# A change to a kernel

A Trainium2 kernel in raw Bass. Each change is traced through the code before it is run; then its result is given, and at the end why.

## The inputs

The reference program's inputs, by name, type and shape:

~~~text
x: float32 [16, 128, 256]
ctx_2048: float32 [16, 128, 256]
L0_attn_wq: float32 [256, 256]
L0_attn_wk: float32 [256, 256]
L0_attn_wv: float32 [256, 256]
L0_attn_wo: float32 [256, 256]
L0_attn_bern_u: float32 [1, 16]
L0_ffn_router_w: float32 [32, 256]
L0_ffn_e_bias: float32 [32]
L0_ffn_W_gate: float32 [32, 256, 128]
L0_ffn_W_up: float32 [32, 256, 128]
L0_ffn_W_down: float32 [32, 128, 256]
L0_ffn_shared_gate: float32 [256, 256]
L0_ffn_shared_up: float32 [256, 256]
L0_ffn_shared_down: float32 [256, 256]
L1_attn_W_key: float32 [64, 256]
L1_attn_W_value: float32 [64, 256]
L1_attn_W_output: float32 [256, 64]
L1_attn_W_shift: float32 [256, 256]
L1_attn_gate: float32 [256]
L1_attn_time_decay: float32 [64]
L1_attn_time_first: float32 [64]
L1_attn_ln_gamma: float32 [256]
L1_attn_ln_beta: float32 [256]
L1_ffn_router_w: float32 [256, 8]
L1_ffn_gate_up_w: float32 [8, 256, 256]
L1_ffn_down_w: float32 [8, 128, 256]
L1_ffn_shared_gate_w: float32 [256, 128]
L1_ffn_shared_up_w: float32 [256, 128]
L1_ffn_shared_down_w: float32 [128, 256]
~~~

## The kernel

This version passes the check below. Parts that the changes do not touch are left out, as marked.

~~~python
from contextlib import ExitStack
import concourse.bass as bass
from concourse import mybir
F32 = mybir.dt.float32
I32 = mybir.dt.int32
U32 = mybir.dt.uint32
ALU = mybir.AluOpType
ACT = mybir.ActivationFunctionType
AX = mybir.AxisListType
NB, T, D = 16, 128, 256
KT = D // 128
EPS = 1e-5
# ... lines 13 to 18 left out
HX = 8
# ... lines 20 to 24 left out
                      ("back_to1", 32), ("tile", 39), ("tile_row", 39)):
# ... lines 26 to 59 left out
EX0, TOP0, GROUPS, TOPG = 32, 4, 8, 3
# ... lines 61 to 68 left out
EX1, TOP1, I1 = 8, 2, 128
# ... lines 70 to 72 left out
ROWS1 = EX1 * REGION1 + (EX1 - 1) * T
ROW1 = D + 1
def await_count(eng, sem, count):
    if isinstance(count, int) and count <= 0:
        return
    eng.wait_ge(sem, count)
# ... lines 79 to 87 left out
    def did(self, ins):
        ins.then_inc(self.sem, 1)
        self.n += 1
    def sync(self, eng, but=0):
        await_count(eng, self.sem, self.base + self.n - but)
def buffer_uses(n, past=0):
    return lambda k, m: (n - k + past) // m + 1
def pipeline(eng, step, head, unroll, last_phase, count=None, per_step=0, total=NB,
             past=0, per_turn=None, begun=0, between=None):
# ... lines 97 to 114 left out
        count.base, count.n = base + turns * n0, 0
# ... lines 116 to 119 left out
def decoder_kernel(nc, A, out):
    with ExitStack() as ctx:
# ... lines 122 to 125 left out
        bank = ctx.enter_context(nc.psum_tensor("bank", [128, 8, 512], F32))
        x_sb = keep("x_sb", [128, NB, D])
        moments = keep("moments", [128, NB, 2])
        mean_var = keep("mean_var", [128, 2, 2])
        zero_eps = keep("zero_eps", [128, 2])
        rstd = keep("rstd", [128, NB])
# ... lines 132 to 134 left out
        def table(name, rows=128):
            at, width = CONST_AT[name]
            return const[0:rows, at:at + width]
# ... lines 138 to 141 left out
        rstd_ready = sem("rstd_ready")
        x_ready = sem("x_ready")
# ... lines 144 to 150 stand in the diff
        c_q1 = keep("c_q1", [128, 2, 2, D])
        c_rm = keep("c_rm", [128, 2, 2])
# ... lines 153 to 166 left out
        cross = {k: [sem(f"c_{k}{i}") for i in range(m)] for k, m in (("ctx_in", 2), ("vT_in", 2))}
        cross |= {k: sem(f"c_{k}") for k in (
# ... lines 169 to 244 left out
        RG = 4
# ... lines 246 to 252 left out
        r_top = sb("r_top", [128, RG, 8])
# ... lines 254 to 262 left out
        both = sb("both", [128, NB * ROW + GB * TOP0 * D])
# ... lines 264 to 284 left out
        slots_zero, y_zero, y_used = sem("slots_zero"), sem("y_zero"), sem("y_used")
        back_zero, back_to_ready, d_to_ready = sem("back_zero"), sem("back_to_ready"), sem("d_to_ready")
# ... lines 287 to 320 left out
        (f_loaded, f_pe, f_h_ready, f_hT_in_psum, f_hT_ready, f_shift_in_psum, f_xs_ready, f_var_ready,
         f_rstd_ready, f_z_ready, f_zT_in_psum, f_zT_ready, f_kv_in_psum, f_k_ready, f_wkvx_ready,
         f_state_ready, f_out_in_psum, f_gate_exp, f_setup) = (sem(x) for x in (
             "f_loaded", "f_pe", "f_h_ready", "f_hT_in_psum", "f_hT_ready", "f_shift_in_psum",
             "f_xs_ready", "f_var_ready", "f_rstd_ready", "f_z_ready", "f_zT_in_psum", "f_zT_ready",
             "f_kv_in_psum", "f_k_ready", "f_wkvx_ready", "f_state_ready", "f_out_in_psum", "f_gate_exp",
# ... lines 327 to 340 stand in the diff
        l_hot = spare[:, 128:192].rearrange("p (a b c) -> p a b c", a=RG, b=TOP1)
        l_t = spare[:, 192:256].rearrange("p (a b c) -> p a b c", a=RG, b=TOP1)
        l_over = spare[:, 256:384].rearrange("p (a b) -> p a b", a=EX1)
        l_past = spare[:, 384:696].rearrange("p (a b) -> p a b", a=TILES1)
        l_of = spare[:, 696:774].rearrange("p (a b) -> p a b", a=2)
        l_chosen = spare[:, 774:806].rearrange("p (a b) -> p a b", a=RG)
        l_seen = sb("l_seen", [128, EX1])
        l_all = sb("l_all", [128, EX1])
        l_slot = sb("l_slot", [128, NB, TOP1], U32)
# ... lines 350 to 352 left out
        rows1 = both[:, 0:NB * TOP1 * ROW1].rearrange("p (b k d) -> p b k d", b=NB, k=TOP1)
        o_y = both[:, 0:NB * TOP1 * D].rearrange("p (b k d) -> p b k d", b=NB, k=TOP1)
        l_sig = m_sig[:, :, :].rearrange("p a b -> p (a b)")
        l_hid = [r_t[:, :, :, :].rearrange("p a b c -> p (a b c)"), m_wdn[:, :, :].rearrange("p a b -> p (a b)")]
# ... lines 357 to 362 left out
        xp1_dram = nc.dram_tensor("xp1_dram", (ROWS1, ROW1), F32).ap()
# ... lines 364 to 374 left out
        def stats(dve, count, b, ready=None, way=0):
# ... lines 376 to 379 left out
        def stats_part(dve, count, b, part, ready=None, way=0):
# ... lines 381 to 389 left out
        def pool_rstd(pool, b, done, stats_of=None, ready=None):
            await_count(pool, stats_of or stats_ready, done + b + 1)
# ... lines 392 to 476 left out
        def attn_scalar(act):
            nc.scalar.preload_act_table_set("natural_log_exp_and_others")
            count = act_chain
            def step(n, u, uses):
# ... lines 481 to 499 left out
                if live(n, 3):
                    act.wait_ge(a_s_shifted, n - 2)
                    nc.scalar.activation(a_p[:, p1], a_p[:, p1], ACT.Exp,
                                         scale=HD0 ** -0.5).then_inc(a_p_ready, 1)
# ... lines 504 to 507 left out
                if live(n, 5):
# ... lines 509 to 512 left out
                    nc.scalar.activation(a_inv[:, :], a_inv[:, :], ACT.Exp,
                                         scale=-1.0).then_inc(a_inv_ready, 1)
            pipeline(act, step, 8, 4, 5, count, 1)
        def attn_vector(dve):
            count = dve_chain
            def step(n, u, uses):
# ... lines 519 to 610 left out
                if live(n, 6):
                    dve.wait_ge(x_ready, n - 5)
# ... lines 613 to 631 left out
        def attn_gpsimd(pool):
            for q in range(4):
                pool.wait_ge(stats_ready, 4 * q + 4)
                nc.gpsimd.tensor_tensor(rstd[:, 4 * q:4 * q + 4], moments[:, 4 * q:4 * q + 4, 1],
                                        minus_half[:, 0:1].to_broadcast([128, 4]),
                                        ALU.pow).then_inc(rstd_ready, 4)
        def parity_rows(par, j):
            return 32 * j + (16 if par == 0 else 0)
# ... lines 640 to 646 stand in the diff
            for half in range(2):
                for j in range(4):
# ... lines 649 to 655 left out
        def cross0_tensor(pe, done):
            S = cross
            def scores(t, par):
                pe.wait_ge(S["k_ready"], 2 * t + 1 + par)
                pe.wait_ge(S["qm_ready"], 2 * t + 1 + par)
                for mh in range(2):
                    for j in range(4):
                        if mh == 0:
                            if par == 0 and j < 2:
                                await_count(pe, S["max_ready"], HX * (t - 1) + 7 + j)
                            elif par == 0:
                                if t == 2 and j == 3:
                                    pe.wait_ge(S["mx_ready"], 1)
                                await_count(pe, S["e_ready"], HX * (t - 3) + 5 + j - 2)
                            elif j < 3:
                                await_count(pe, S["max_ready"], HX * t + 2 + j)
                            else:
                                await_count(pe, S["e_ready"], HX * (t - 2) + 1)
# ... lines 674 to 680 left out
            def scores_T(t, par):
# ... lines 682 to 684 left out
                for half in range(2):
                    for j in range(4):
                        if half == 0:
                            if par == 0 and j < 2:
                                await_count(pe, S["e_ready"], HX * (b - 1) + 7 + j)
                            elif par == 0 and j == 2:
                                await_count(pe, S["mx_ready"], min(t, NB))
                            elif par == 0:
                                await_count(pe, S["max_ready"], min(HX * t + 1, HX * NB))
                            elif j < 3:
                                await_count(pe, S["e_ready"], HX * b + 2 + j)
                            else:
                                await_count(pe, S["max_ready"], min(HX * t + 5, HX * NB))
# ... lines 698 to 704 left out
            def maxima(t):
                pe.wait_ge(S["max_ready"], HX * t + HX)
# ... lines 707 to 741 left out
        def exps(act, b, c, banks, par, scale):
            for j in range(4):
                act.wait_ge(cross["sT_in_psum"], HX * c + 4 * par + j + 1)
                if j == 0:
                    await_count(act, cross["pv_done"], c - 1)
                nc.scalar.activation(c_e[:, b % 2, par, j, :], bank[:, banks[j], :], ACT.Exp,
                                     scale=scale).then_inc(cross["e_ready"], 1)
# ... lines 749 to 836 left out
        def cross0_gpsimd(pool, rdone):
            S = cross
            for t in range(NB + 5):
                if 1 <= t <= NB:
                    pool.wait_ge(S["mx_ready"], t)
                    pool.wait_ge(S["qm_ready"], 2 * t)
                    await_count(pool, S["sT_in_psum"], HX * (t - 2))
                    nc.gpsimd.tensor_tensor(
                        c_q1[:, (t - 1) % 2].rearrange("p o m -> p (o m)"),
                        c_qm[:, (t - 1) % 2].rearrange("p o m -> p (o m)"), c_mx[:, :],
                        ALU.subtract).then_inc(S["q1_ready"], 1)
# ... lines 848 to 855 left out
                if t == 1:
                    pool.wait_ge(x_ready, NB)
                    nc.gpsimd.memset(g_y[:, :, :, :], 0.0).then_inc(y_zero, 1)
                    nc.gpsimd.tensor_copy(rows[:, :, D + TOP0:D + 2 * TOP0],
                                          table("back_to").rearrange("p (b k) -> p b k", k=TOP0)
                                          ).then_inc(back_to_ready, 1)
# ... lines 862 to 870 left out
        def cross0_sync(sp):
            for t in range(NB + 1):
# ... lines 873 to 876 left out
                if t == 1:
                    sp.wait_ge(x_ready, NB)
# ... lines 879 to 886 left out
        def cross1_tensor(pe, done):
            S = cross
            def scores_T(t, par):
# ... lines 890 to 892 left out
                    pe.wait_ge(S["unit_ready"], 3 * b + 3)
# ... lines 894 to 912 stand in the diff
                            head_rows(c_qn[:, b % 2, par, :], j), start=True, stop=True,
# ... lines 914 to 916 left out
            pe.wait_ge(f_xs_ready, NB)
# ... lines 918 to 933 stand in the diff
                        pe.wait_ge(x_ready, done)
# ... lines 935 to 973 stand in the diff
                    p1 = (t - 1) % 2
                    dve.wait_ge(S["inv_norm"], t)
                    await_count(dve, S["sT_in_psum"], HX * (NB + t - 2) if t >= 3 else 0)
# ... lines 977 to 982 left out
                if t < NB:
                    dve.wait_ge(S["ss_in_psum"], t + 1)
                    await_count(dve, S["unit_ready"], 3 * t)
                    nc.vector.tensor_scalar(c_ss[:, :], bank[:, ring1(t, 4), :], 1e-24, None,
                                            ALU.max).then_inc(S["ss_ready"], 1)
# ... lines 988 to 996 stand in the diff
                    nc.gpsimd.tensor_tensor(c_sq[:, D:2 * D], c_ctx[:, t % 2, :], c_ctx[:, t % 2, :],
# ... lines 998 to 1002 left out
                if 4 <= t < NB + 4:
# ... lines 1004 to 1011 stand in the diff
                    load_context(sp, t, NB + t, (cross["unit_ready"], 3 * (t - 1)))
                if t >= 1:
                    load_contextT(sp, t - 1, NB + t - 1)
        def shared_tensor(pe, done):
            def step(n, u, uses):
# ... lines 1017 to 1044 left out
                if live(n, 2):
                    pe.wait_ge(m_hidT_ready, n - 1)
                    await_count(pe, x_ready, done + n - 2)
# ... lines 1048 to 1055 left out
                    nc.tensor.matmul(rank, table("before"), r_chosen[:, :, :], start=True, stop=False)
# ... lines 1057 to 1062 left out
            pe.wait_ge(cross["att_ready"], NB)
# ... lines 1064 to 1066 left out
        def shared_scalar(act, done):
            def step(n, u, uses):
                if live(n, 1):
                    act.wait_ge(m_gu_in_psum, n)
                    await_count(act, m_hid_ready, n - 2)
                    nc.scalar.activation(m_sig[:, (u - 1) % 2, :], bank[:, SGU[(u - 1) % 2], 0:SH0],
                                         ACT.Sigmoid).then_inc(m_sig_ready, 1)
# ... lines 1074 to 1092 left out
        def shared_vector(dve, done):
# ... lines 1094 to 1159 left out
            def slots(n, uses):
                dve.wait_ge(m_rank_in_psum, uses(RG, RG))
                rank_of = bank[:, 5, 0:RG * EX0].rearrange("p (b e) -> p b e", e=EX0)
                rank, slot, over = (x[:, :, :] for x in r_k)
# ... lines 1164 to 1209 left out
        def dispatch_gpsimd(pool):
            pool.wait_ge(slots_zero, 16 * 6)
            pool.wait_ge(back_to_ready, 1)
            for b in range(NB):
# ... lines 1214 to 1216 left out
                for k in range(TOP0):
                    pool.indirect_dma_start(
                        out=xp_dram, out_offset=bass.IndirectOffsetOnAxis(ap=m_slot[:, b, k:k + 1], axis=0),
                        in_=rows[:, b, :], in_offset=None, bounds_check=SLOTS - 1,
                        oob_is_err=False).then_inc(rows_sent, 16)
# ... lines 1222 to 1306 left out
        def expert_gpsimd(pool):
            pool.wait_ge(back_zero, 16 * NB)
            for e in range(EX0):
                pool.wait_ge(d_to_ready, e + 1)
                pool.wait_ge(d_y_ready, e + 1)
                pool.indirect_dma_start(
                    out=back_dram, out_offset=bass.IndirectOffsetOnAxis(ap=d_to[:, e % 4:e % 4 + 1], axis=0),
                    in_=d_y[:, e % 2, :], in_offset=None, bounds_check=TOP0 * NB * T - 1,
                    oob_is_err=False).then_inc(y_stored[e % 2], 16)
# ... lines 1316 to 1382 left out
        def shift_scalar(act, done):
            count = act_chain
            def step(n, u, uses):
                p0, p1 = u % 2, (u - 1) % 2
                if live(n, 4):
# ... lines 1388 to 1390 left out
                    count.did(nc.scalar.activation(e, bank[0:NS, KV[p0], 0:T], ACT.Exp, bias=f_bias[:, 2:3],
                                                   scale=-1.0))
# ... lines 1393 to 1424 left out
        def shift_vector(dve, done, rdone):
            count = dve_chain
            def step(n, u, uses):
# ... lines 1428 to 1474 left out
                if live(n, 5) and not live(n, 0):
                    dve.wait_ge(x_ready, done + n - 4)
                    stats(dve, count, n - 5)
                if live(n, 0):
                    dve.wait_ge(y_in[u % GB], 16 * uses(0, GB))
                    beside = live(n, 5)
                    for k in range(TOP0):
# ... lines 1482 to 1487 left out
                        else:
                            ins.then_inc(y_used, 1)
                        if beside and k < 3:
                            if k == 0:
                                dve.wait_ge(x_ready, done + n - 4)
# ... lines 1493 to 1495 left out
                    dve.wait_ge(y_used, n + 1)
# ... lines 1497 to 1512 left out
        def shift_gpsimd(pool, done, rdone):
            for n in range(NB + 5):
# ... lines 1515 to 1520 left out
                if live(n, 5):
                    pool_rstd(pool, n - 5, rdone)
                if live(n, 0):
# ... lines 1524 to 1543 stand in the diff
                                 l_chosen[:, b:b + 1, :].to_broadcast([128, RG - 1 - b, EX1]),
                                 start=False, stop=False)
            nc.tensor.matmul(l_ranks, ones, l_seen[:, :].unsqueeze(1).to_broadcast([128, RG, EX1]),
                             start=False, stop=True).then_inc(l_rank_in_psum, 1)
        def count_rows(pe):
            pe.wait_ge(l_seen_ready, 1)
            nc.tensor.matmul(l_totals, ones, l_seen[:, :], start=True, stop=True).then_inc(l_rank_in_psum, 1)
        def shared_gate_up(pe, g):
            pe.wait_ge(l_hT_ready, RG * g + RG)
            await_count(pe, l_hid_ready, g)
            for half in range(2):
                for t in range(KT):
                    mm = nc.tensor.matmul(bank[:, half, :], wgu[:, EX1, t, half * I1:half * I1 + I1],
                                          l_hT[:, t, RG * g:RG * g + RG, :], start=(t == 0), stop=(t == KT - 1))
            mm.then_inc(l_gu_in_psum, 1)
        def shared_down(pe, g, done):
            pe.wait_ge(l_hid_ready, g + 1)
            for q in range(2 * g, 2 * g + 2):
                await_count(pe, x_ready, done + 2 * q)
                for i in range(2):
                    b = 2 * (q % 2) + i
# ... lines 1565 to 1586 stand in the diff
                           ).then_inc(l_hT_ready, 1)
# ... lines 1588 to 1623 stand in the diff
            nc.vector.tensor_scalar(l_h[:, r % 2, :], x_sb[:, r, :], moments[:, r, 0:1], rstd[:, r:r + 1],
                                    ALU.subtract, ALU.mult).then_inc(l_h_ready, 1)
        def top_picks(dve, g):
            count = dve_chain
            dve.wait_ge(l_logit_ready, RG * g + RG)
            await_count(dve, l_prob_ready, g)
            logit = l_logit[:, g % 2]
            for b in range(RG):
                ins = nc.vector.max(r_top[:, b, :], logit[:, b, :])
                if b < RG - 1:
                    count.did(ins)
            ins.then_inc(l_top_ready, 1)
            count.sync(dve)
            dve.wait_ge(l_top_ready, g + 1)
            for b in range(RG):
                if b == 0:
                    hold(dve)
                count.did(nc.vector.max_index(r_topi[:, b, :], r_top[:, b, :], logit[:, b, :]))
            count.sync(dve)
            count.did(nc.vector.tensor_copy(l_pick[:, :, :], r_topi[:, :, 0:TOP1]))
            count.sync(dve)
            await_count(dve, l_rank_in_psum, g)
            count.did(nc.vector.tensor_tensor(
                l_hot[:, :, :, :], table("iota32")[:, 0:EX1].unsqueeze(1).unsqueeze(2).to_broadcast([128, RG, TOP1, EX1]),
                l_pick[:, :, :].unsqueeze(3).to_broadcast([128, RG, TOP1, EX1]), ALU.is_equal))
            count.sync(dve)
            nc.vector.tensor_tensor(l_chosen[:, :, :], l_hot[:, :, 0, :], l_hot[:, :, 1, :],
                                    ALU.add).then_inc(l_hot_ready, 1)
# ... lines 1652 to 1665 stand in the diff
            count.did(nc.vector.tensor_tensor(
                l_t[:, :, :, :], l_hot[:, :, :, :], l_ranks.unsqueeze(2).to_broadcast([128, RG, TOP1, EX1]),
                ALU.mult))
            count.sync(dve)
            count.did(nc.vector.tensor_reduce(l_rank[:, :, :], l_t[:, :, :, :], AX.X, ALU.add))
            count.did(nc.vector.tensor_reduce(l_all[:, :], l_chosen[:, :, :].rearrange("p b e -> p e b"), AX.X,
                                              ALU.add))
            count.sync(dve)
            nc.vector.scalar_tensor_tensor(
                l_slot[:, RG * g:RG * g + RG, :], l_pick[:, :, :], float(REGION1), l_rank[:, :, :],
                ALU.mult, ALU.add).then_inc(l_slot_ready, 1)
            ins = nc.vector.tensor_tensor(l_seen[:, :], l_seen[:, :], l_all[:, :], ALU.add)
            if RG * g + RG < NB:
                count.did(ins)
                count.sync(dve)
                dve.wait_ge(l_slot_ready, g + 1)
            else:
                ins.then_inc(l_seen_ready, 1)
        def shared_hidden(dve, g):
            count = dve_chain
            dve.wait_ge(l_sig_ready, g + 1)
            await_count(dve, l_out_in_psum, 2 * (g - 1))
            count.did(nc.vector.tensor_tensor(l_sig[:, :], bank[:, 0, :], l_sig[:, :], ALU.mult))
            count.sync(dve)
            nc.vector.tensor_tensor(l_hid[g % 2], bank[:, 1, :], l_sig[:, :], ALU.mult).then_inc(l_hid_ready, 1)
        def shared_add(dve, q):
            dve.wait_ge(l_out_in_psum, q + 1)
# ... lines 1693 to 1718 stand in the diff
            def seq(ins):
                count.did(ins)
                count.sync(dve)
            dve.wait_ge(l_rank_in_psum, NB // RG + 1)
            stt(l_fill[:, :], table("iota32")[:, 0:EX1], float(REGION1), l_totals, ALU.mult, ALU.add
                ).then_inc(l_plan_ready, 1)
            seq(tt(l_over[:, :, :], l_totals.unsqueeze(2).to_broadcast([128, EX1, NB]),
                   table("tile_row")[:, 0:NB].unsqueeze(1).to_broadcast([128, EX1, NB]), ALU.is_gt))
            seq(nc.vector.tensor_reduce(l_tiles[:, 0, :], l_over[:, :, :], AX.X, ALU.add))
            seq(nc.vector.tensor_tensor_scan(l_tiles[:, 1, :], ones[:, 0:EX1], l_tiles[:, 0, :], 0.0,
                                             ALU.mult, ALU.add))
            seq(tt(l_past[:, :, :], table("tile").unsqueeze(2).to_broadcast([128, TILES1, EX1]),
                   l_tiles[:, 1, :].unsqueeze(1).to_broadcast([128, TILES1, EX1]), ALU.is_ge))
            seq(nc.vector.tensor_reduce(l_of[:, 0, :], l_past[:, :, :], AX.X, ALU.add))
            nc.vector.tensor_copy(l_expert[:, :], l_of[:, 0, :]).then_inc(l_plan_ready, 1)
            seq(tt(l_past[:, :, :], l_past[:, :, :],
                   l_tiles[:, 0, :].unsqueeze(1).to_broadcast([128, TILES1, EX1]), ALU.mult))
            seq(nc.vector.tensor_reduce(l_of[:, 1, :], l_past[:, :, :], AX.X, ALU.add))
            seq(stt(l_of[:, 1, :], l_of[:, 1, :], -float(T), table("tile_row"), ALU.mult, ALU.add))
            stt(l_row[:, :], l_of[:, 0, :], float(REGION1), l_of[:, 1, :], ALU.mult, ALU.add
                ).then_inc(l_plan_ready, 1)
# ... lines 1740 to 1775 left out
        def tile_scalar(act):
            for n in range(TILES1 + 3):
# ... lines 1778 to 1783 left out
                if live(n, 1, TILES1):
                    act.wait_ge(d_gu_in_psum, c)
                    act.wait_ge(d_hid_ready, c - 2)
                    nc.scalar.activation(t_sig[:, (c - 1) % 2, :], bank[:, 6 + (c - 1) % 2, 0:I1],
                                         ACT.Sigmoid).then_inc(d_sig_ready, 1)
# ... lines 1789 to 1818 left out
        def combine_vector(dve, done):
            dve.wait_ge(x_ready, done)
            for q in range(NB // 2):
                dve.wait_ge(ring_in[q], 32 * EX0 // RING + 16)
                for k in range(TOP1):
                    if k:
                        dve_chain.sync(dve)
                    ins = nc.vector.tensor_tensor(x_sb[:, 2 * q:2 * q + 2, :], o_y[:, 2 * q:2 * q + 2, k, :],
                                                  x_sb[:, 2 * q:2 * q + 2, :], ALU.add)
# ... lines 1828 to 1847 stand in the diff
                pool.wait_ge(d_y_ready, EX0 + n + 1)
                if n >= 4:
                    pool.wait_ge(t_sent[n % 4], 16 * (n // 4))
                pool.indirect_dma_start(
                    out=back1_dram, out_offset=bass.IndirectOffsetOnAxis(ap=t_to[:, n % YBUF:n % YBUF + 1], axis=0),
                    in_=t_y[:, n % YBUF, :], in_offset=None, bounds_check=TOP1 * NB * T - 1,
                    oob_is_err=False).then_inc(t_sent[n % 4], 16)
        def moe1_sync(sp):
            sp.wait_ge(l_plan_ready, 1)
            for e in range(EX1):
                first = sp.value_load(l_fill[0:1, e:e + 1], min_val=0, max_val=EX1 * REGION1)
                sp.dma_start(xp1_dram[bass.ds(first, T), :],
                             xp1_dram[EX1 * REGION1:EX1 * REGION1 + T, :]).then_inc(l_loaded, 16)
            sp.wait_ge(l_loaded, 16 * (6 + EX1))
            sp.wait_ge(l_sent, 16 * NB * TOP1)
            sp.wait_ge(l_plan_ready, 3)
            for n in range(TILES1):
# ... lines 1865 to 1868 left out
                sp.dma_start(d_x[:, c % XBUF, 0:ROW1],
                             xp1_dram[bass.ds(first, T), :]).then_inc(d_x_in[c % XBUF], 16)
# ... lines 1871 to 1876 left out
            for q in range(NB // 2):
                sp.wait_ge(x_ready, 6 * NB + 2 * q + 2)
                sp.dma_start(out[2 * q:2 * q + 2].rearrange("b t d -> t b d"),
                             x_sb[:, 2 * q:2 * q + 2, :]).then_inc(out_stored, 16)
# ... lines 1881 to 1883 left out
        def load_router_inputs(sp):
# ... lines 1885 to 1887 left out
            sp.dma_start(m_bias[:, :], A["e_bias"].to_broadcast([128, EX0])).then_inc(m_w_loaded, 16)
        def zero_slots(sp):
# ... lines 1890 to 1894 left out
            sp.dma_start(xp1_dram[EX1 * REGION1:ROWS1, :].rearrange("(p r) d -> p (r d)", p=128),
                         zero[:, 0:(EX1 - 1) * ROW1]).then_inc(slots_zero, 16)
# ... lines 1897 to 1899 left out
        def load_back(sp, b):
# ... lines 1901 to 1903 left out
            await_count(sp, y_used, b - GB + 1)
            sp.dma_start(g_y[:, b % GB], back_dram[:, :].rearrange("(k b p) d -> b p k d", k=TOP0, b=NB)[b]
                         ).then_inc(y_in[b % GB], 16)
        def load_shift_inputs(sp):
# ... lines 1908 to 1910 left out
            sp.dma_start(f_gate[:, 0, :], A["gate"].to_broadcast([128, D])).then_inc(f_loaded, 16)
# ... lines 1912 to 1916 left out
        def _(pe):
            attn_tensor(pe)
            cross0_tensor(pe, NB)
            shared_tensor(pe, 2 * NB)
# ... lines 1921 to 1927 stand in the diff
            attn_scalar(act)
            cross0_scalar(act)
            shared_scalar(act, 2 * NB)
# ... lines 1931 to 1937 stand in the diff
            attn_vector(dve)
            cross0_vector(dve, NB)
            shared_vector(dve, 2 * NB)
# ... lines 1941 to 1947 stand in the diff
        def _(pool):
# ... lines 1949 to 1963 left out
            dispatch_gpsimd(pool)
# ... lines 1965 to 1971 stand in the diff
            sp.dma_start(const[:, :], A["const"]).then_inc(const_loaded, 16)
# ... lines 1973 to 1976 left out
            sp.dma_start(bern[:, 0, :], A["bern_u"].to_broadcast([NK0, H0])).then_inc(w_loaded, 16)
# ... lines 1978 to 1986 left out
            sp.dma_start(l_wr[:, :, :], A["router1"].rearrange("(t p) o -> p t o", p=128)
                         ).then_inc(l_loaded, 16)
            for t in range(KT):
                sp.dma_start(wgu[:, 0:EX1, t, :],
                             A["gate_up"][:, t * 128:(t + 1) * 128, :].rearrange("e p i -> p e i")
                             ).then_inc(l_loaded, 16)
            sp.dma_start(wgu[:, EX1], A["shared1_gu"].rearrange("(t p) i -> p t i", p=128)
                         ).then_inc(l_loaded, 16)
            sp.dma_start(wdn[:, 0:EX1, :], A["down"].rearrange("e p o -> p e o")).then_inc(l_loaded, 16)
            sp.dma_start(wdn[:, EX1, :], A["shared1_down"]).then_inc(l_loaded, 16)
# ... lines 1997 to 2039 left out
~~~

## The check

Each version is built for the chip and then run in the instruction-level simulator with its race detector on. The run must end, and the outputs must be finite and agree with the reference within bounds. A version can fail by a data race, a semaphore race, a deadlock, NaN or inf, wrong values, a read of memory that it has not written, or a refusal by the build. The simulator fills memory that was never written with NaN and refuses most reads of bytes that still belong to an earlier tile. The race detector takes semaphore waits and drains, with what follows from them, as order. Queue order serves between TensorE's matmuls and transposes, except in the row-tile case below; on another engine it does not order a compute instruction's write after an earlier compute instruction's read, whatever the distance. It also counts as data races, when nothing orders them, two engines on one PSUM bank and 32-partition quadrant, reads included; two matmuls from different row tiles of one tiling mode into one bank and quadrant; and two Pool instructions in which different Q7 cores both read or both write the same 16 partitions, the cores being counted from each operand's start partition. A wait on an engine's compute instruction covers its earlier compute instructions. Most reads of SBUF or PSUM bytes last written under another tensor's name are refused, padding included.

## Change 1, to the kernel above

~~~diff
--- before.py
+++ after.py
@@ -144,7 +144,7 @@
         out_stored = sem("out_stored")
         dve_chain, act_chain = Count(sem("dve_done")), Count(sem("act_done"))
         RING0 = (4, 5, 6, 7, 1, 2, 3)
-        RING1 = (7, 0, 1, 2, 5, 3, 6)
+        RING1 = (7, 0, 1, 2, 5, 6)
         c_ctx = keep("c_ctx", [128, 2, D])
         c_k = keep("c_k", [128, 4, 2, D])
         c_qm = keep("c_qm", [128, 2, 2, D])
@@ -327,14 +327,14 @@
              "f_setup"))
         l_wr = sb("l_wr", [128, KT, EX1])
         XT, HIDT = (3, 4), (5, 2)
-        l_ranks = bank[:, 5, 0:RG * EX1].rearrange("p (b e) -> p b e", e=EX1)
-        l_totals = bank[:, 5, RG * EX1:RG * EX1 + EX1]
+        l_ranks = bank[:, 3, D + 32:D + 32 + RG * EX1].rearrange("p (b e) -> p b e", e=EX1)
+        l_totals = bank[:, 3, D + 16:D + 16 + EX1]
         l_h = m_hc
         l_hT = h_all[:, :, :].rearrange("p (t b) c -> p t (b c)", t=KT).rearrange("p t (b c) -> p t b c", b=NB)
         spare = c_max[:, :, :, :, :].rearrange("p a b c d -> p (a b c d)")
         l_logit = spare[:, 0:64].rearrange("p (a b c) -> p a b c", a=2, b=RG)
         l_prob = spare[:, 64:72].rearrange("p (b c) -> p b c", b=RG)
-        l_scale = spare[:, 72:88].rearrange("p (a b c) -> p a b c", a=2, b=RG)
+        l_scale = spare[:, 72:80].rearrange("p (b c) -> p b c", b=RG)
         l_pick = spare[:, 88:96].rearrange("p (b c) -> p b c", b=RG)
         l_rank = spare[:, 96:104].rearrange("p (b c) -> p b c", b=RG)
         l_tiles = spare[:, 104:120].rearrange("p (a b) -> p a b", a=2)
@@ -640,7 +640,7 @@
         def ring0(t, slot):
             return RING0[(17 * t + slot) % 7]
         def ring1(t, slot):
-            return RING1[(9 * t + slot) % 7]
+            return RING1[(9 * t + slot) % 6]
         def head_rows(ap, j):
             return ap[32 * j:32 * j + 32]
         def weigh(pe, b, par, den, pv):
@@ -894,19 +894,16 @@
                 for half in range(2):
                     for j in range(4):
                         if half == 0:
-                            if par == 0 and j < 2:
-                                if b:
-                                    pe.wait_ge(S["e_ready"], HX * (c - 1) + 3 + j)
-                            elif par == 0 and j == 2:
+                            if par == 0 and j == 1:
                                 pe.wait_ge(S["ss_ready"], min(t, NB))
                             elif par == 0:
                                 if b:
-                                    pe.wait_ge(S["e_ready"], HX * (c - 1) + 5)
-                            elif j < 2:
+                                    pe.wait_ge(S["e_ready"], HX * (c - 1) + (4 if j == 0 else 3 + j))
+                            elif j == 0:
                                 if b:
-                                    pe.wait_ge(S["e_ready"], HX * (c - 1) + 7 + j)
+                                    pe.wait_ge(S["e_ready"], HX * (c - 1) + 8)
                             else:
-                                pe.wait_ge(S["e_ready"], HX * c + 1 + j - 2)
+                                pe.wait_ge(S["e_ready"], HX * c + j)
                         mm = nc.tensor.matmul(
                             bank[:, ring1(t, 5 * par + j), half * D:half * D + D],
                             head_rows(c_kn[:, b % 2, half * 128:half * 128 + 128], j),
@@ -918,16 +915,19 @@
             pe.wait_ge(f_wkvx_ready, NB)
             pe.wait_ge(f_hT_ready, 2 * NB)
             pe.wait_ge(f_zT_ready, NB)
-            for t in range(NB + 3):
+            pe.wait_ge(l_loaded, 16 * 6)
+            for t in range(NB + 12):
+                if 7 <= t < NB + 7:
+                    turn_rows(pe, t - 7)
                 if 2 <= t < NB + 2:
                     scores_T(t, 0)
                 if t < NB:
                     pe.wait_ge(S["sq_ready"], t + 1)
                     if t >= 3:
-                        pe.wait_ge(S["e_ready"], HX * (NB + t - 3) + 6)
+                        pe.wait_ge(S["e_ready"], HX * (NB + t - 3) + 7)
                     nc.tensor.matmul(bank[:, ring1(t, 4), :], table("group_ones"), c_sq[:, :],
                                      start=True, stop=True).then_inc(S["ss_in_psum"], 1)
-                if t >= 3:
+                if 3 <= t < NB + 3:
                     pe.wait_ge(S["vT_ready"], 2 * (NB + t - 2))
                     pe.wait_ge(S["e_ready"], HX * (NB + t - 3) + 4)
                     if t == 3:
@@ -935,39 +935,64 @@
                     pe.wait_ge(S["att_ready"], NB + t - 3)
                     weigh(pe, t - 3, 0, 0, 4)
                     weigh(pe, t - 3, 0, 1, 4)
+                if t >= NB + 3 and (t - NB - 3) % 2 == 0 and t < NB + 11:
+                    shared_gate_up(pe, (t - NB - 3) // 2)
+                if 7 <= t < NB + 7:
+                    route_logits(pe, t - 7)
                 if 2 <= t < NB + 2:
                     scores_T(t, 1)
-                if t >= 3:
+                if t >= 12 and t % RG == 0 and t < NB + 12:
+                    rank_rows(pe, t // RG - 3)
+                if 3 <= t < NB + 3:
                     pe.wait_ge(S["e_ready"], HX * (NB + t - 3) + 8)
                     weigh(pe, t - 3, 1, 0, 4)
                     weigh(pe, t - 3, 1, 1, 4).then_inc(S["pv_done"], 1)
+                if t == NB + 9:
+                    count_rows(pe)
+                if t >= NB + 4 and (t - NB - 4) % 2 == 0:
+                    shared_down(pe, (t - NB - 4) // 2, done + NB)
         def cross1_scalar(act):
             S, count = cross, act_chain
-            for t in range(NB + 4):
-                if t >= 4:
+            for t in range(NB + 11):
+                if t == NB + 4:
+                    nc.scalar.preload_act_table(ACT.Sigmoid)
+                if t >= 12 and t % RG == 0:
+                    pick_probs(act, t // RG - 3)
+                if 4 <= t < NB + 4:
                     inverse_log(act, NB + t - 4, 4)
                 if 1 <= t <= NB:
                     act.wait_ge(S["ss_ready"], t)
                     count.did(nc.scalar.activation(c_ss[:, :], c_ss[:, :], ACT.Ln))
-                if t >= 4:
+                if 4 <= t < NB + 4:
                     inverse(act)
                 if 1 <= t <= NB:
                     count.sync(act)
                     nc.scalar.activation(c_ss[:, :], c_ss[:, :], ACT.Exp,
                                          scale=-0.5).then_inc(S["inv_norm"], 1)
+                if 7 <= t < NB + 7:
+                    keep_hT(act, t - 7)
                 if 2 <= t < NB + 2:
-                    for par in range(2):
-                        exps(act, t - 2, NB + t - 2, [ring1(t, 5 * par + j) for j in range(4)], par, 5.0)
+                    exps(act, t - 2, NB + t - 2, [ring1(t, j) for j in range(4)], 0, 5.0)
+                if 7 <= t < NB + 7:
+                    keep_logits(act, t - 7)
+                if 2 <= t < NB + 2:
+                    exps(act, t - 2, NB + t - 2, [ring1(t, 5 + j) for j in range(4)], 1, 5.0)
+                if t >= NB + 4 and (t - NB - 4) % 2 == 0:
+                    shared_sigmoid(act, (t - NB - 4) // 2)
         def cross1_vector(dve, done, rdone):
             S, count = cross, dve_chain
-            for t in range(NB + 4):
-                b = t - 4
+            count.did(nc.vector.memset(l_seen[:, :], 0.0))
+            count.sync(dve)
+            for t in range(NB + 13):
+                b = t - 4 if t < NB + 4 else -1
                 if t < NB:
                     dve.wait_ge(rstd_ready, rdone + t + 1)
                     await_count(dve, S["unit_ready"], 3 * (t - 1))
                     nc.vector.tensor_scalar(
                         c_h[:, t % 2, :], x_sb[:, t, :], moments[:, t, 0:1], rstd[:, t:t + 1],
                         ALU.subtract, ALU.mult).then_inc(S["h_ready"], 1)
+                if 6 <= t < NB + 6:
+                    row_norm(dve, t - 6, rdone + NB)
                 if b >= 0:
                     attend(dve, b, NB + b, 4, done)
                 if 1 <= t <= NB:
@@ -988,9 +1013,27 @@
                 if b >= 0:
                     dve.wait_ge(x_ready, done + b + 1)
                     stats(dve, count, b)
+                if t >= 11 and t % RG == 3 and t < NB + 11:
+                    top_picks(dve, t // RG - 2)
+                if t >= 12 and t % RG == 0 and t < NB + 12:
+                    row_scales(dve, t // RG - 3)
+                    row_slots(dve, t // RG - 3)
+                if 13 <= t:
+                    weighted_rows(dve, t - 13)
+                if t >= NB + 4 and (t - NB - 4) % 2 == 0 and t < NB + 12:
+                    shared_hidden(dve, (t - NB - 4) // 2)
+                if t == NB + 9:
+                    plan_vector(dve)
+            for q in range(NB // 2):
+                shared_add(dve, q)
         def cross1_gpsimd(pool, rdone):
             S = cross
-            for t in range(NB + 5):
+            for t in range(NB + 14):
+                if t == 2:
+                    pool.wait_ge(y_used, NB)
+                    pool.wait_ge(rows_sent, 16 * NB * TOP0)
+                    nc.gpsimd.tensor_copy(rows1[:, :, :, D], table("back_to1").rearrange("p (b k) -> p b k", k=TOP1)
+                                          ).then_inc(back_to_ready, 1)
                 if t < NB:
                     pool.wait_ge(S["ctx_in"][t % 2], 16 * (NB // 2 + t // 2 + 1))
                     await_count(pool, S["ss_in_psum"], t)
@@ -1004,8 +1047,12 @@
                     residual(pool, t - 4, NB + t - 4)
                 if 2 <= t < NB + 2:
                     weights_padded(pool, t - 2, NB + t - 2)
-                if 5 <= t:
+                if 5 <= t < NB + 5:
                     pool_rstd(pool, t - 5, rdone + NB)
+                if t == 13:
+                    pool.wait_ge(back_to_ready, 2)
+                if 14 <= t < NB + 14:
+                    send_rows(pool, t - 14)
         def cross1_sync(sp):
             for t in range(NB + 1):
                 if t < NB:
@@ -1524,20 +1571,20 @@
                     pool_rstd(pool, n, 0, collect_stats, collect_rstd)
         def turn_rows(pe, r):
             pe.wait_ge(l_h_ready, r + 1)
-            await_count(pe, l_hT_ready, r)
+            await_count(pe, l_logit_ready, r)
+            await_count(pe, l_slot_ready, (r - 5) // RG)
             for t in range(KT):
                 mm = nc.tensor.transpose(bank[:, 3, t * T:(t + 1) * T], l_h[:, r % 2, t * 128:(t + 1) * 128], ident)
             mm.then_inc(l_hT_in_psum, 1)
         def route_logits(pe, r):
             pe.wait_ge(l_hT_ready, r + 1)
-            await_count(pe, l_logit_ready, r)
             for t in range(KT):
-                mm = nc.tensor.matmul(bank[:, 4, 0:EX1], l_hT[:, t, r, :], l_wr[:, t, :],
+                mm = nc.tensor.matmul(bank[:, 3, D:D + EX1], l_hT[:, t, r, :], l_wr[:, t, :],
                                       start=(t == 0), stop=(t == KT - 1))
             mm.then_inc(l_logit_in_psum, 1)
         def rank_rows(pe, g):
             pe.wait_ge(l_hot_ready, g + 1)
-            await_count(pe, l_slot_ready, g)
+            pe.wait_ge(l_logit_ready, min(RG * g + 6, NB))
             nc.tensor.matmul(l_ranks, table("before"), l_chosen[:, :, :], start=True, stop=False)
             for b in range(RG - 1):
                 nc.tensor.matmul(l_ranks[:, b + 1:RG, :], ones,
@@ -1565,22 +1612,6 @@
                     mm = nc.tensor.matmul(bank[:, 2, i * D:i * D + D], l_hid[g % 2][:, b * T:b * T + T],
                                           wdn[:, EX1, :], start=True, stop=True)
                 mm.then_inc(l_out_in_psum, 1)
-        def route_tensor(pe, done):
-            pe.wait_ge(cross["att_ready"], 2 * NB)
-            pe.wait_ge(l_loaded, 16 * 6)
-            for n in range(NB + 2 * RG + 1):
-                if n < NB:
-                    turn_rows(pe, n)
-                if n >= 9 and n % RG == 1:
-                    shared_gate_up(pe, (n - 9) // RG)
-                if 1 <= n <= NB:
-                    route_logits(pe, n - 1)
-                if n >= 6 and n % RG == 2 and (n - 6) // RG < NB // RG:
-                    rank_rows(pe, (n - 6) // RG)
-                if n >= 11 and n % RG == 3:
-                    shared_down(pe, (n - 11) // RG, done)
-                if n == NB + 3:
-                    count_rows(pe)
         def keep_hT(act, r):
             act.wait_ge(l_hT_in_psum, r + 1)
             nc.scalar.copy(l_hT[:, :, r, :], bank[:, 3, 0:D].rearrange("p (t c) -> p t c", t=KT)
@@ -1588,36 +1619,19 @@
         def keep_logits(act, r):
             act.wait_ge(l_logit_in_psum, r + 1)
             await_count(act, l_hot_ready, r // RG - 1)
-            nc.scalar.copy(l_logit[:, r // RG % 2, r % RG, :], bank[:, 4, 0:EX1]).then_inc(l_logit_ready, 1)
+            nc.scalar.copy(l_logit[:, r // RG % 2, r % RG, :], bank[:, 3, D:D + EX1]).then_inc(l_logit_ready, 1)
         def pick_probs(act, g):
             act.wait_ge(l_top_ready, g + 1)
             await_count(act, l_scale_ready, g)
-            nc.scalar.activation(l_prob[:, :, :], r_top[:, :, 0:TOP1], ACT.Sigmoid).then_inc(l_prob_ready, 1)
-        def weighted_rows(act, g):
-            act.wait_ge(l_scale_ready, g + 1)
-            act.wait_ge(back_to_ready, 2)
-            for i in range(RG):
-                b = RG * g + i
-                for k in range(TOP1):
-                    nc.scalar.activation(rows1[:, b, k, 0:D], x_sb[:, b, :], ACT.Identity,
-                                         scale=l_scale[:, 0, i, k:k + 1],
-                                         bias=l_scale[:, 1, i, k:k + 1]).then_inc(l_row_ready, 1)
+            if g < 2:
+                nc.scalar.activation(l_prob[:, :, :], r_top[:, :, 0:TOP1], ACT.Exp, scale=-1.0
+                                     ).then_inc(l_prob_ready, 1)
+            else:
+                nc.scalar.activation(l_prob[:, :, :], r_top[:, :, 0:TOP1], ACT.Sigmoid).then_inc(l_prob_ready, 1)
         def shared_sigmoid(act, g):
             act.wait_ge(l_gu_in_psum, g + 1)
             await_count(act, l_hid_ready, g)
             nc.scalar.activation(l_sig[:, :], bank[:, 0, :], ACT.Sigmoid).then_inc(l_sig_ready, 1)
-        def route_scalar(act):
-            nc.scalar.preload_act_table(ACT.Sigmoid)
-            for n in range(NB + 2 * RG + 1):
-                if n < NB:
-                    keep_hT(act, n)
-                if 1 <= n <= NB:
-                    keep_logits(act, n - 1)
-                if n >= 5 and n % RG == 1 and (n - 5) // RG < NB // RG:
-                    pick_probs(act, (n - 5) // RG)
-                    weighted_rows(act, (n - 5) // RG)
-                if n >= 9 and n % RG == 1:
-                    shared_sigmoid(act, (n - 9) // RG)
         def row_norm(dve, r, rdone):
             dve.wait_ge(rstd_ready, rdone + r + 1)
             await_count(dve, l_hT_in_psum, r - 1)
@@ -1652,14 +1666,23 @@
         def row_scales(dve, g):
             count, b0 = dve_chain, RG * g
             dve.wait_ge(l_prob_ready, g + 1)
-            await_count(dve, l_row_ready, RG * TOP1 * g)
-            count.did(nc.vector.tensor_tensor(
-                l_scale[:, 0], l_prob[:, :, :], rstd[:, b0:b0 + RG].unsqueeze(2).to_broadcast([128, RG, TOP1]),
-                ALU.mult))
-            count.sync(dve)
-            nc.vector.scalar_tensor_tensor(
-                l_scale[:, 1], l_scale[:, 0], -1.0, moments[:, b0:b0 + RG, 0:1].to_broadcast([128, RG, TOP1]),
-                ALU.mult, ALU.mult).then_inc(l_scale_ready, 1)
+            if g < 2:
+                count.did(nc.vector.tensor_scalar(l_prob[:, :, :], l_prob[:, :, :], 1.0, None, ALU.add))
+                count.sync(dve)
+                count.did(nc.vector.reciprocal(l_prob[:, :, :], l_prob[:, :, :]))
+                count.sync(dve)
+            await_count(dve, l_row_ready, TOP1 * (RG * g - 1))
+            nc.vector.tensor_tensor(
+                l_scale[:, :, :], l_prob[:, :, :], rstd[:, b0:b0 + RG].unsqueeze(2).to_broadcast([128, RG, TOP1]),
+                ALU.mult).then_inc(l_scale_ready, 1)
+        def weighted_rows(dve, b):
+            dve.wait_ge(l_scale_ready, b // RG + 1)
+            if b == 0:
+                dve.wait_ge(back_to_ready, 2)
+            for k in range(TOP1):
+                nc.vector.tensor_scalar(rows1[:, b, k, 0:D], x_sb[:, b, :], moments[:, b, 0:1],
+                                        l_scale[:, b % RG, k:k + 1], ALU.subtract,
+                                        ALU.mult).then_inc(l_row_ready, 1)
         def row_slots(dve, g):
             count = dve_chain
             dve.wait_ge(l_rank_in_psum, g + 1)
@@ -1693,26 +1716,6 @@
             nc.vector.tensor_tensor(x_sb[:, 2 * q:2 * q + 2, :].rearrange("p b d -> p (b d)"), bank[:, 2, :],
                                     x_sb[:, 2 * q:2 * q + 2, :].rearrange("p b d -> p (b d)"),
                                     ALU.add).then_inc(x_ready, 2)
-        def route_vector(dve, rdone):
-            count = dve_chain
-            count.did(nc.vector.memset(l_seen[:, :], 0.0))
-            count.sync(dve)
-            for n in range(NB + 2 * RG):
-                if n < NB:
-                    row_norm(dve, n, rdone)
-                if n >= 5 and n % RG == 1 and (n - 5) // RG < NB // RG:
-                    top_picks(dve, (n - 5) // RG)
-                    row_scales(dve, (n - 5) // RG)
-                if n >= 10 and n % RG == 2:
-                    shared_hidden(dve, (n - 10) // RG)
-                if n >= 6 and n % RG == 2 and (n - 6) // RG < NB // RG:
-                    row_slots(dve, (n - 6) // RG)
-                if n >= 11 and n % RG == 3:
-                    dve.wait_ge(l_row_ready, RG * TOP1 * ((n - 11) // RG + 1))
-                    shared_add(dve, 2 * ((n - 11) // RG))
-                    shared_add(dve, 2 * ((n - 11) // RG) + 1)
-                if n == NB + 3:
-                    plan_vector(dve)
         def plan_vector(dve):
             count = dve_chain
             tt, stt = nc.vector.tensor_tensor, nc.vector.scalar_tensor_tensor
@@ -1828,20 +1831,14 @@
                     if k < TOP1 - 1:
                         dve_chain.did(ins)
                 ins.then_inc(x_ready, 2)
-        def dispatch1_gpsimd(pool):
-            pool.wait_ge(rows_sent, 16 * NB * TOP0)
-            nc.gpsimd.tensor_copy(rows1[:, :, :, D], table("back_to1").rearrange("p (b k) -> p b k", k=TOP1)
-                                  ).then_inc(back_to_ready, 1)
-            pool.wait_ge(back_to_ready, 2)
-            for b in range(NB):
-                if b % RG == 0:
-                    pool.wait_ge(l_slot_ready, b // RG + 1)
-                for k in range(TOP1):
-                    pool.wait_ge(l_row_ready, TOP1 * b + k + 1)
-                    pool.indirect_dma_start(
-                        out=xp1_dram, out_offset=bass.IndirectOffsetOnAxis(ap=l_slot[:, b, k:k + 1], axis=0),
-                        in_=rows1[:, b, k, :], in_offset=None, bounds_check=ROWS1 - 1,
-                        oob_is_err=False).then_inc(l_sent, 16)
+        def send_rows(pool, b):
+            pool.wait_ge(l_slot_ready, b // RG + 1)
+            for k in range(TOP1):
+                pool.wait_ge(l_row_ready, TOP1 * b + k + 1)
+                pool.indirect_dma_start(
+                    out=xp1_dram, out_offset=bass.IndirectOffsetOnAxis(ap=l_slot[:, b, k:k + 1], axis=0),
+                    in_=rows1[:, b, k, :], in_offset=None, bounds_check=ROWS1 - 1,
+                    oob_is_err=False).then_inc(l_sent, 16)
         def tile_gpsimd(pool):
             for n in range(TILES1):
                 pool.wait_ge(d_to_ready, EX0 + n + 1)
@@ -1921,7 +1918,6 @@
             expert_tensor(pe)
             shift_tensor(pe, 3 * NB)
             cross1_tensor(pe, 4 * NB)
-            route_tensor(pe, 5 * NB)
             tile_tensor(pe)
         @block.scalar
         def _(act):
@@ -1931,7 +1927,6 @@
             expert_scalar(act)
             shift_scalar(act, 3 * NB)
             cross1_scalar(act)
-            route_scalar(act)
             tile_scalar(act)
         @block.vector
         def _(dve):
@@ -1941,7 +1936,6 @@
             expert_vector(dve)
             shift_vector(dve, 3 * NB, 3 * NB)
             cross1_vector(dve, 4 * NB, 3 * NB)
-            route_vector(dve, 4 * NB)
             tile_vector(dve)
             combine_vector(dve, 6 * NB)
         @block.gpsimd
@@ -1965,7 +1959,6 @@
             expert_gpsimd(pool)
             shift_gpsimd(pool, 3 * NB, 3 * NB)
             cross1_gpsimd(pool, 3 * NB)
-            dispatch1_gpsimd(pool)
             tile_gpsimd(pool)
         @block.sync
         def _(sp):
~~~

### Trace

1. Hunks in order.
 - `RING1` loses bank 3; `ring1` becomes modulo 6.
 - `l_ranks` and `l_totals` move from bank 5 to bank 3; `l_scale` shrinks to one [4,2] buffer.
 - `scores_T` waits are rewritten.
 - `cross1_tensor`, `cross1_scalar`, `cross1_vector` and `cross1_gpsimd` absorb the routing work; every `shared_add` goes after the vector loop.
 - `turn_rows` waits on `l_logit_ready` and `l_slot_ready`; logits move to bank 3 columns 256-263; `rank_rows` waits on `l_logit_ready`.
 - `pick_probs` uses Exp for g < 2, and `row_scales` completes it.
 - `weighted_rows` moves to Vector, `send_rows` to Pool.
 - The four route functions, `dispatch1_gpsimd` and their calls go.

2. Ring. 9t mod 6 is 0 for even t and 3 for odd t. At t=2, slots 0..8 are banks 7,0,1,2,5,6,7,0,1. At t=3 they are 2,5,6,7,0,1,2,5,6. Each bank returns six slots later.
 - Slot 0 follows the previous slot 3, and e +4 is awaited.
 - Slot 1 follows the norm sum, and `ss_ready` t is awaited.
 - Slots 2 and 3 follow slots 5 and 6: +5 and +6.
 - Slot 4 follows slot 7: +7.
 - Slot 5 follows slot 8: +8.
 - Slots 6, 7 and 8 follow the same step's slots 0, 1 and 2: `HX * c + j`.
 The ring waits agree. At t=1 the norm sum uses bank 0. The readers of the shift phase are mostly left out; three `f_` waits and `f_xs_ready` stand before the loop.

3. Bank 3 layout: transposes 0-255, logits 256-263, totals 272-279, ranks 288-319, all under 512 columns. Do two accumulation groups open together? `route_logits` issues its two matmuls together, and `rank_rows` issues its whole group together. On TensorE nothing comes between them, so no `first_mm` clears an open group.

4. Bank 3 between engines. The Trainium skill's PSUM page makes disjoint columns of one bank and quadrant collide all the same, reads against reads included. TensorE at t=12 runs `turn_rows(5)`, `route_logits(5)`, `rank_rows(0)`. The last waits `l_hot_ready` 1 and `min(RG * g + 6, NB)` = 6, so `keep_logits(5)` has finished. That side is ordered.

5. What holds the next transpose away from Vector's read of the ranks? Vector at t=12 runs `row_norm(6)`, then attention work, `row_scales(0)` and `row_slots(0)`. The last waits `l_rank_in_psum` 1 and reads `l_ranks.unsqueeze(2)`. TensorE at t=13 begins with `turn_rows(6)`, whose waits are:
 - `l_h_ready` 7, given by `row_norm(6)`, before `row_slots(0)` on Vector's queue;
 - `l_logit_ready` 6, given by ScalarE at its t=12;
 - `await_count(pe, l_slot_ready, (r - 5) // RG)` = 1 // 4 = 0, which `await_count` skips.

6. An indirect order? Between `rank_rows(0)` and `turn_rows(6)` TensorE waits `e_ready` 8*(16+9)+8, from ScalarE at t=11, and runs `weigh(9, 1)`. The body of `weigh` is left out; its named inputs come from earlier steps. ScalarE at t=12 waits `l_top_ready` 1 and `ss_ready` 12, both from Vector at t=11, and attention results that precede `row_slots`. Nothing printed comes after the rank read. `turn_rows(6)` writes bank 3 on all quadrants while `row_slots(0)` may read it. `keep_hT(6)` on ScalarE is equally unordered with that read. The first `l_slot_ready` wait of 1 comes at r=9. For g=1, `turn_rows(10)` waits only 5 // 4 = 1 where 2 is needed. `turn_rows(7)` is covered, since `row_norm(7)` stands after `row_slots(0)`.

7. `l_scale` as a single buffer. Does row 3 still see its own scale? `weighted_rows(3)` runs at Vector t=16, but `row_scales(1)` stands before it in the same trip, waiting only `TOP1 * (RG * g - 1)` = 6 row increments. It replaces all four entries, so row 3 is multiplied by row 7's scale. The same happens to rows 7 and 11. The chain waits in `row_slots(1)` order the write before the read, so this is a value fault rather than a race.

8. Shared expert tail. TensorE t=19 is `shared_gate_up(0)`, t=20 is `shared_down(0, 80)`, t=21 is `shared_gate_up(1)`. Inside `shared_down(0)`, q=0 waits `x_ready` 80, reached after attention. For q=1 it waits 82. The increment past 80 comes from `shared_add(0)`, which now stands after Vector's whole `for t` loop.

9. Can Vector leave that loop? At t=22 `shared_hidden(1)` waits `l_sig_ready` 2, ScalarE's `shared_sigmoid(1)` waits `l_gu_in_psum` 2, and `shared_gate_up(1)` is queued behind the blocked `shared_down(0)`. The cycle closes: a certain hang once the run gets that far.

10. Remaining places.
 - Exp then `1 + e` and reciprocal is a sigmoid; `reciprocal` on Vector with SBUF operands is legal, and its chain waits are present.
 - `l_prob` is rewritten by ScalarE only after `l_scale_ready` g.
 - Vector's (x - mean) * scale equals the old scale and bias form, with two fp32 pointer scalars.
 - Column D of `rows1` is written by Pool at t=2 after `y_used` NB and `rows_sent` full; Vector waits `back_to_ready` 2 before columns 0..D-1.
 - `send_rows` waits both the slot and the row counts.
 - The banks 0 and 1 used by `shared_gate_up(0)` at t=19 follow the last `weigh`, which awaited all exponentials.
 - `l_seen` is zeroed with a chain wait before `top_picks`.

11. Weighing. Three faults stand: the unordered bank 3 accesses at TensorE t=13 against Vector t=12, the overwritten `l_scale` at t=16, and the cycle at t=20 to 22. The value fault needs a finished run. The bank 3 pair holds on every schedule, because no wait links its two sides, and both its instructions execute before the hang. A detector that reports at the access meets it first; one that spoke only after a finished run would leave the hang as the result. The forecast is a data race in bank 3, with deadlock as the nearest alternative.

Verdict before the run: it fails with a data race (chance of passing: 2 in 100).

### Result

The version failed with a data race.

~~~text
PsumBankConflict: PSUM bank conflict (core 0): PE WRITE(bank) and the earlier DVE READ(bank) both use PSUM bank 3, partitions 0-31, and nothing orders them: the earlier instruction is DVE instruction #1545 and engine PE is only synchronized with DVE instructions through #1534.
Prior Instruction I-12584 : DVE TensorTensor wait:S[l_rank_in_psum]>=1 out=[dt.float32@c_max_set+192:[[1024, 128], [1, 64]]] in=[dt.float32@c_max_set+128:[[1024, 128], [1, 64]], dt.float32@bank_set+1824:[[4096, 128], [8, 4], [0, 2], [1, 8]]] op=AluOpType.mult  update:S[dve_done]++1
Current Instruction I-4574 :  PE Matmult wait:S[l_logit_ready]>=6 out=[dt.float32@bank_set+1536:[[4096, 128], [1, 128]]] in=[dt.float32@const_set:[[937, 128], [1, 128]], dt.float32@m_hc_set:[[512, 128], [1, 128]]] start_tensor_calc=True stop_tensor_calc=True is_transpose=True tile_size=(128, 128) tile_position=(0, 0) 
~~~

## Trying a fix

Steps 5 and 6 found it: bank offset 1824 is `l_ranks`, read by DVE #1545; offset 1536 is the transpose of `turn_rows(6)`, behind `l_logit_ready` 6. The slot wait needs `(r - 2) // RG`, mending row 10 too. Steps 7 to 9 need curing as well.

~~~diff
--- before.py
+++ after.py
@@ -1017,14 +1017,17 @@
                     top_picks(dve, t // RG - 2)
                 if t >= 12 and t % RG == 0 and t < NB + 12:
+                    if t >= 13:
+                        weighted_rows(dve, t - 13)
                     row_scales(dve, t // RG - 3)
                     row_slots(dve, t // RG - 3)
-                if 13 <= t:
+                elif 13 <= t:
                     weighted_rows(dve, t - 13)
+                if t >= NB + 5:
+                    dve.wait_ge(l_row_ready, 2 * TOP1 * (t - NB - 4))
+                    shared_add(dve, t - NB - 5)
                 if t >= NB + 4 and (t - NB - 4) % 2 == 0 and t < NB + 12:
                     shared_hidden(dve, (t - NB - 4) // 2)
                 if t == NB + 9:
                     plan_vector(dve)
-            for q in range(NB // 2):
-                shared_add(dve, q)
         def cross1_gpsimd(pool, rdone):
             S = cross
@@ -1573,5 +1576,5 @@
             pe.wait_ge(l_h_ready, r + 1)
             await_count(pe, l_logit_ready, r)
-            await_count(pe, l_slot_ready, (r - 5) // RG)
+            await_count(pe, l_slot_ready, (r - 2) // RG)
             for t in range(KT):
                 mm = nc.tensor.transpose(bank[:, 3, t * T:(t + 1) * T], l_h[:, r % 2, t * 128:(t + 1) * 128], ident)
@@ -1672,5 +1675,5 @@
                 count.did(nc.vector.reciprocal(l_prob[:, :, :], l_prob[:, :, :]))
                 count.sync(dve)
-            await_count(dve, l_row_ready, TOP1 * (RG * g - 1))
+            await_count(dve, l_row_ready, RG * TOP1 * g)
             nc.vector.tensor_tensor(
                 l_scale[:, :, :], l_prob[:, :, :], rstd[:, b0:b0 + RG].unsqueeze(2).to_broadcast([128, RG, TOP1]),
~~~

Rows 6, 10 and 14 now wait for `l_slot_ready` 1, 2 and 3, each given one Vector trip earlier. Row 3 is weighted before `row_scales(1)`, which waits for 8 row increments. `shared_add` runs at t=21 to 28, after the rows it overwrites were read, and before `plan_vector` needs TensorE at t=25. That breaks the cycle. The risk is the tile phase, whose use of bank 3 is mostly left out; it weighs little. Chance of passing: 84 in 100.

The patched version passed the check.

The run confirms the four edits together: no race, no hang, values within bounds, though the patched version was not run on a chip. No edit is proven alone. The patch cures the fault. It gives up the overlap of `turn_rows(6)` with `row_slots(0)` up to its `l_slot_ready` increment, and likewise for row 10. In the forecast, "before `plan_vector`" holds for q=0 to 4; q=5 to 7 run at t=26 to 28, after it.

## Why change 1 failed

Disjoint columns do not separate two engines: the check and the Trainium skill's PSUM page go by bank and 32-partition quadrant. Before the change the ranks lay in bank 5 and the transposes in bank 3, so these two never met. By that skill page an overlap on a chip raises `PSUM_COLLISION` and can return wrong data, so a chip is exposed too, depending on timing (not run).

The trace in hindsight. The forecast was right, by the real cause: step 5 decided it. Step 1 errs, without bearing on the verdict: it counts four route functions, but the diff removes three (`route_tensor`, `route_scalar` and `route_vector`) beside `dispatch1_gpsimd`. It also has `send_rows` move to Pool, but that work already stood on Pool, in `dispatch1_gpsimd`.

Step 6 rested partly on the left-out body of `weigh`; the message settles that no order came from there.

Steps 7 to 9 named two further faults, neither reached in the failing run. The patched version has neither, but no run showed either of them by itself.

To carry over. When a PSUM result is moved into a bank and quadrant that other engines also use, work out for each access there, reads included, which wait orders it against the accesses of the other engines, and from which index that wait covers them, since disjoint columns do not separate two engines in one bank and quadrant.
